# A change to a kernel

A Trainium2 kernel in Tile for eight cores. Each change is traced through the code before it is run; then its result is given, and at the end why.

## The inputs

From the reference program:

~~~python
kernel_name = 'mk_recurrent_d1_jaxref_r4_f56dfe'
_drawn_inputs = setup_float32
def setup_float32(seed: int=0):
    np.random.seed(seed)
    _w = jnp.asarray
    def _L0_attn_setup():
        import jax, jax.numpy as jnp
        import numpy as np
        HEADS = 16
        key = jax.random.key(0)
        ks = jax.random.split(key, 5)
        B, T, D = (2, 512, 512)
        s = 0.02
        return {'x': jax.random.normal(ks[0], (B, T, D), dtype=jnp.float32), 'Wq': jax.random.normal(ks[1], (D, D), dtype=jnp.float32) * s, 'Wk': jax.random.normal(ks[2], (D, D), dtype=jnp.float32) * s, 'Wv': jax.random.normal(ks[3], (D, D), dtype=jnp.float32) * s, 'Wo': jax.random.normal(ks[4], (D, D), dtype=jnp.float32) * s}
    _L0_attn_in = _L0_attn_setup()
    def _L0_ffn_setup():
        import jax, jax.numpy as jnp
        import numpy as np
        LN_EPS = 1e-05
        Q_EPS = 1e-05
        def ternary_quantize(w):
            scale = jnp.mean(jnp.abs(w))
            return jnp.clip(jnp.round(w / (scale + Q_EPS)), -1.0, 1.0)
        def layernorm(x, gamma, beta):
            mu = jnp.mean(x, axis=-1, keepdims=True)
            var = jnp.mean(jnp.square(x - mu), axis=-1, keepdims=True)
            return (x - mu) * jax.lax.rsqrt(var + LN_EPS) * gamma + beta
        key = jax.random.key(0)
        k_x, k_w = jax.random.split(key)
        B, S, D_IN, D_OUT = (4, 512, 512, 512)
        x = jax.random.normal(k_x, (B, S, D_IN), dtype=jnp.float32)
        std = np.sqrt(2.0 / D_OUT).astype(np.float32)
        weight = jax.random.normal(k_w, (D_OUT, D_IN), dtype=jnp.float32) * std
        bias = jnp.zeros((D_OUT,), dtype=jnp.float32)
        ln_gamma = jnp.ones((D_IN,), dtype=jnp.float32)
        ln_beta = jnp.zeros((D_IN,), dtype=jnp.float32)
        return {'x': x, 'weight': weight, 'bias': bias, 'ln_gamma': ln_gamma, 'ln_beta': ln_beta}
    _L0_ffn_in = _L0_ffn_setup()
    _d = {'L0_attn_x': _L0_attn_in['x'], 'L0_attn_Wq': _L0_attn_in['Wq'], 'L0_attn_Wk': _L0_attn_in['Wk'], 'L0_attn_Wv': _L0_attn_in['Wv'], 'L0_attn_Wo': _L0_attn_in['Wo'], 'L0_ffn_weight': _L0_ffn_in['weight'], 'L0_ffn_bias': _L0_ffn_in['bias'], 'L0_ffn_ln_gamma': _L0_ffn_in['ln_gamma'], 'L0_ffn_ln_beta': _L0_ffn_in['ln_beta']}
    _x0 = _d['L0_attn_x']
    _d['L0_attn_x'] = jax.random.normal(jax.random.fold_in(jax.random.key(0), 1), (2, 2048, 512), dtype=_x0.dtype)
    del _x0
    return _d
def setup_float32(seed=0):
    import zlib
    import numpy as np
    out = dict(_drawn_inputs(seed))
    spreads = {'L0_ffn_bias': (0.0, 0.8), 'L0_ffn_ln_gamma': (1.0, 0.6), 'L0_ffn_ln_beta': (0.0, 0.8)}
    factors = {'L0_attn_Wq': 8.0, 'L0_attn_Wk': 8.0}
    for name, (base, spread) in spreads.items():
        noise = np.random.default_rng([zlib.crc32(name.encode()), seed]).standard_normal(out[name].shape)
        drawn = base * np.exp(spread * noise) if base else spread * noise
        out[name] = jnp.asarray(drawn.astype(out[name].dtype))
    for name, factor in factors.items():
        out[name] = (out[name] * factor).astype(out[name].dtype)
    return out
def setup_inputs():
    return {k: jnp.asarray(v).astype(jnp.bfloat16) for k, v in setup_float32(0).items()}
~~~

## The kernel

This version passes the check below.

~~~python
from concourse import bass, mybir
from concourse.replica_groups import get_cc_xor_peer_info
ACT = mybir.ActivationFunctionType
OP = mybir.AluOpType
BF = mybir.dt.bfloat16
F32 = mybir.dt.float32
ENG = mybir.EngineType
N_CORES = 8
GROUPS = [list(range(N_CORES))]
T = 2048
D = 512
P = 128
NT = T // P
DH = 32
CW = 48
VW = 4 * CW
SCALE = 1.0 / (T ** 0.5)
EPS = 1e-5
CHUNKS = [(0, 256), (256, 512), (768, 512), (1280, 512), (1792, 256)]
OWN_TILES = [[0, 4], [1], [2], [3]]
ACT_EVAC = (0, 1)
BG = 0.42
DIRECT = (3, 4)
def input_shard_spec():
    eight = ("core_a", "core_b", "hbm")
    return {
        "L0_attn_x": ("core_a", None, None),
        "L0_attn_Wq": (None, eight),
        "L0_attn_Wk": (None, eight),
        "L0_attn_Wv": (None, eight),
    }
def kernel(tc, ins, outs):
    nc = tc.nc
    x, out = ins["L0_attn_x"], outs[0]
    pid = nc.sync.partition_id()
    grp = nc.sync.snap(pid % 4)
    with (
        tc.sbuf_pool(name="const", bufs=1) as cst,
        tc.sbuf_pool(name="data", bufs=1) as dat,
        tc.sbuf_pool(name="work", bufs=2) as wrk,
        tc.sbuf_pool(name="probs", bufs=12) as prb,
        tc.sbuf_pool(name="hold", bufs=3) as hld,
        tc.psum_pool(name="ps_s", bufs=2) as ps_s,
        tc.psum_pool(name="ps_a", bufs=1) as ps_a,
        tc.psum_pool(name="ps_m", bufs=2) as ps_m,
    ):
        def bank(shape, dt, name):
            return ps_m.tile(shape, dt, name=name, tag="bank")
        def evac(on_act, dst, src):
            if on_act:
                nc.scalar.copy(dst, src)
            else:
                nc.vector.tensor_copy(dst, src)
        def own_of(i):
            k = next(k for k, m in enumerate(OWN_TILES) if i in m)
            r0 = sum(CHUNKS[m][1] // 4 for m in OWN_TILES[k] if m < i)
            return k, r0, CHUNKS[i][1] // 4
        xown = [dat.tile([P, D], BF, name=f"xown{k}") for k in range(4)]
        ends = x[:, :, :].rearrange("o (q r) d -> (o q) r d", r=256)[0:8:7, bass.ds(grp * 64, 64), :]
        nc.sync.dma_start(out=xown[0][:], in_=ends)
        for i in (1, 2, 3):
            t0, w = CHUNKS[i]
            src = x[0:1, t0:t0 + w, :][:, bass.ds(grp * P, P), :].rearrange("o p d -> (o p) d")
            nc.sync.dma_start(out=xown[i][:], in_=src)
        wsb = {}
        for name in ("Wk", "Wq", "Wv"):
            w = cst.tile([P, 4, 64], BF, name=f"w_{name}")
            nc.scalar.dma_start(out=w[:], in_=ins[f"L0_attn_{name}"][:, :].rearrange("(k p) c -> p k c", p=P))
            wsb[name] = w
        fw = cst.tile([P, 4, D], BF, name="fw")
        nc.sync.dma_start(out=fw[:], in_=ins["L0_ffn_weight"][:, :].rearrange("(k p) c -> p k c", p=P))
        wo = cst.tile([P, 4, D], BF, name="wo")
        gb = cst.tile([8, P], BF, name="gb")
        brow = cst.tile([1, D], BF, name="brow")
        def late_loads():
            nc.sync.dma_start(out=gb[0:4, :], in_=ins["L0_ffn_ln_gamma"][:].rearrange("(k p) -> k p", p=P))
            nc.sync.dma_start(out=gb[4:8, :], in_=ins["L0_ffn_ln_beta"][:].rearrange("(k p) -> k p", p=P))
            nc.sync.dma_start(out=brow[:], in_=ins["L0_ffn_bias"][:].rearrange("(o d) -> o d", o=1))
            nc.sync.dma_start(out=wo[:], in_=ins["L0_attn_Wo"][:, :].rearrange("(k p) c -> p k c", p=P))
        half = cst.tile([P, 4], F32, name="half")
        nc.gpsimd.memset(half[:], -0.5)
        idn = cst.tile([P, P], BF, name="idn")
        nc.gpsimd.memset(idn[:], 1.0)
        nc.gpsimd.affine_select(out=idn[:], in_=idn[:], pattern=[[-1, P]], base=0, channel_multiplier=1,
                                compare_op=OP.is_equal, fill=0.0)
        ones = cst.tile([1, P], BF, name="ones")
        nc.vector.memset(ones[:], 1.0)
        warm = cst.tile([1, 1], F32, name="warm")
        nc.scalar.activation(warm[:], half[0:1, 0:1], ACT.Exp)
        V = cst.tile([P, NT, VW], BF, name="V")
        fil = cst.tile([P, D], BF, name="fil")
        nc.vector.memset(fil[:], 0.0)
        hm = cst.tile([P, 2], F32, name="hm")
        nc.gpsimd.memset(hm[:], 0.0)
        for h in range(2):
            for b in range(2):
                nc.gpsimd.memset(hm[64 * b + 32 * h:64 * b + 32 * h + 32, h:h + 1], 1.0)
        ones_f = cst.tile([P, P], F32, name="ones_f")
        hot = cst.tile([P, 80], BF, name="hot")
        ind = cst.tile([64, NT], BF, name="ind")
        def late_constants():
            nc.gpsimd.memset(V[:].rearrange("p j (c e) -> p (j c) e", e=CW)[:, :, DH:CW], 1.0)
            nc.gpsimd.memset(ones_f[:], 1.0)
            nc.gpsimd.memset(hot[:], 0.0)
            nc.gpsimd.memset(hot[:, 15:48:32], 1.0)
            nc.gpsimd.memset(ind[:], 1.0)
            for m in (0, 32):
                d = ind[m:m + 32, :]
                nc.gpsimd.affine_select(out=d, in_=d, pattern=[[-1, NT]], base=-1, channel_multiplier=1,
                                        compare_op=OP.is_ge, fill=0.0)
        def spin(n):
            ps = bank([P, D], F32, "spin")
            for _ in range(n):
                nc.tensor.matmul(ps[:], lhsT=fil[:, 0:P], rhs=fil[:], start=True, stop=True)
        stt = [cst.tile([P, 6], F32, name=f"st{k}") for k in range(4)]
        mv = [cst.tile([P, 2], F32, name=f"mv{k}") for k in range(4)]
        rs = [cst.tile([P, 1], F32, name=f"rs{k}") for k in range(4)]
        xn = [dat.tile([P, D], BF, name=f"xn{k}") for k in range(4)]
        xoT = [dat.tile([P, 4, P], BF, name=f"xoT{k}") for k in range(4)]
        def stats(k):
            nc.vector.bn_stats(stt[k][:], xown[k][:])
            nc.vector.bn_aggr(mv[k][:], stt[k][:])
            nc.vector.tensor_scalar_add(rs[k][:], mv[k][:, 1:2], EPS)
            nc.gpsimd.tensor_tensor(rs[k][:], rs[k][:], half[:, 0:1], op=OP.pow)
        def norm(k):
            nc.vector.tensor_scalar(xn[k][:], xown[k][:], mv[k][:, 0:1], rs[k][:, 0:1], OP.subtract, OP.mult)
        def tr_own(k):
            tp = bank([P, 4, P], BF, "tp")
            for d in range(4):
                nc.tensor.transpose(tp[:, d, :], xn[k][:, d * P:(d + 1) * P], idn[:])
            yield 0.3
            evac(True, xoT[k][:], tp[:])
        def send(dst, src, **pattern):
            cc, sems = link
            sem = sems.pop(0)
            inc = cc.remote_dma_broadcast_einops(dst, src, remote_sem=sem, **pattern)
            cc.wait_inc(sem, inc, acquire=[dst])
        def gather(got, rows):
            cc, sems = link
            sem = sems.pop(0)
            for arm in tc.SwitchCoreId([ENG.Pool], n=128):
                rank = arm.logical % N_CORES
                to = [get_cc_xor_peer_info(arm.logical ^ rank ^ r, r, node_id_4=arm.node_id_4) for r in range(N_CORES)]
                if rank:
                    cc.remote_dma(got[rows, rank, :], got[rows, 0, :], remote_sem=sem, pid=to[rank].peer_pid,
                                  routing_id=to[rank].peer_routing_id, dma_engine_mask=to[rank].peer_dma_mask)
                else:
                    total = sum(bin(to[r].peer_dma_mask).count("1") for r in range(1, N_CORES))
                    cc.wait_inc(sem, total, acquire=[got[rows, :, :]])
        xg = [dat.tile([P, N_CORES, 4, w // 4], BF, name=f"xg{i}") for i, (t0, w) in enumerate(CHUNKS)]
        def share(i):
            k, r0, n = own_of(i)
            send(xg[i][:], xoT[k][:, :, r0:r0 + n], repeat="R p k f -> S p R k f")
        qT, kT = {}, {}
        def proj_kq(i, name):
            t0, w = CHUNKS[i]
            ps = bank([P, 4, w // 4], F32, "proj")
            for k in range(4):
                for b in range(2):
                    nc.tensor.matmul(ps[64 * b:64 * b + 64, :, :], lhsT=wsb[name][:, k, :],
                                     rhs=xg[i][:, 4 * b:4 * b + 4, k, :], start=k == 0, stop=k == 3,
                                     tile_position=(0, 64 * b), skip_group_check=True)
                yield w * 0.00055
            src = ps[:].rearrange("p g f -> p (g f)")
            if name == "Wk":
                kT[i] = dat.tile([P, w], BF, name=f"k{i}")
                evac(i in ACT_EVAC, kT[i][:], src)
            else:
                qT[i] = [dat.tile([P, w], BF, name=f"q{i}{h}") for h in range(2)]
                for h in range(2):
                    if h == 0 and i in ACT_EVAC:
                        nc.scalar.activation(qT[i][h][:], src, ACT.Copy, scale=hm[:, h:h + 1])
                    else:
                        nc.vector.tensor_scalar(qT[i][h][:], src, hm[:, h:h + 1], None, OP.mult)
        def proj_v(i, part=0):
            t0, w = CHUNKS[i]
            n = w // 4
            per = P // n
            ps = bank([P, 2, 2, 64], F32, "vps")
            for a in range(2):
                for b in range(2):
                    for k in range(4):
                        for u in range(per):
                            g = (2 * part + a) * per + u
                            nc.tensor.matmul(ps[u * n:(u + 1) * n, a, b, :], lhsT=xg[i][:, 4 * b + g, k, :],
                                             rhs=wsb["Wv"][:, k, :], start=k == 0, stop=k == 3,
                                             tile_position=(0, u * n), skip_group_check=True)
                    yield 0.16
            j = t0 // P + 2 * part
            dst = V[:, j:j + 2, :].rearrange("p j (c e) -> p (j c) e", e=CW)[:, :, 0:DH]
            nc.vector.tensor_scalar_mul(dst, ps[:].rearrange("p a b (h e) -> p (a b h) e", e=DH), 0.5)
        def key_tile(j):
            for i, (t0, w) in enumerate(CHUNKS):
                if t0 <= j * P < t0 + w:
                    return i, (j * P - t0) // P
        mine = [dat.tile([P, 2, w], BF, name=f"mine{i}") for i, (t0, w) in enumerate(CHUNKS)]
        acc, probs, held, onorm = {}, {}, {}, {}
        def make_bins(i):
            t0, w = CHUNKS[i]
            segs = [(j, max(0, j * P - t0), w - max(0, j * P - t0)) for j in range((t0 + w) // P)]
            first = segs[:1]
            diag = [s for s in segs[1:] if s[0] * P >= t0]
            full = [s for s in segs[1:] if s[0] * P < t0]
            bins = []
            for s in first + diag + full:
                for b in bins:
                    if sum(q[2] for q in b) + s[2] <= 512:
                        b.append(s)
                        break
                else:
                    bins.append([s])
            return bins
        BINS = [make_bins(i) for i in range(len(CHUNKS))]
        def scores(i, q, h):
            t0, w = CHUNKS[i]
            b = BINS[i][q]
            sc = ps_s.tile([P, 2, 512], F32, name="sc")
            at = 0
            for (j, off, n) in b:
                kp, ka = key_tile(j)
                for c in range(2):
                    r = slice(64 * c, 64 * c + 64)
                    nc.tensor.matmul(sc[:, c, at:at + n], lhsT=kT[kp][r, ka * P:(ka + 1) * P],
                                     rhs=qT[i][h][r, off:off + n], start=True, stop=True, tile_position=(64 * c, 0))
                at += n
            pt = prb.tile([P, 2, 512], BF, name="pt")
            nc.scalar.activation(pt[:, :, 0:at], sc[:, :, 0:at], ACT.Exp, scale=SCALE)
            at = 0
            for (j, off, n) in b:
                if j * P >= t0:
                    d = pt[:, :, at:at + P]
                    nc.gpsimd.affine_select(out=d, in_=d, pattern=[[0, 2], [1, P]], base=0,
                                            channel_multiplier=-1, compare_op=OP.is_ge, fill=1.0)
                at += n
            probs[i, q, h] = pt
        def masked(dst, i, a, start):
            j = CHUNKS[i][0] // P + a
            nc.tensor.matmul(dst, lhsT=ind[:, j:j + 1].broadcast_to([64, P]), rhs=vtot[:], start=start, stop=True,
                             skip_group_check=True)
        def values(i, q, h):
            t0, w = CHUNKS[i]
            b = BINS[i][q]
            nb = w // 256
            first = q == 0 and h == 0
            last = q == len(BINS[i]) - 1 and h == 1
            if first:
                acc[i] = ps_a.tile([P, 2, 512], F32, name="acc")
            pt = probs.pop((i, q, h))
            if last and i in DIRECT:
                for a in range(w // P):
                    masked(acc[i][:, a // 2, (a % 2) * VW:(a % 2 + 1) * VW], i, a, False)
            fresh = set(range(nb)) if first else set()
            at = 0
            for z, (j, off, n) in enumerate(b):
                for bt in range(2):
                    c = 2 * bt + h
                    for a in range(off // P, w // P):
                        c0 = (a % 2) * VW + c * CW
                        s0 = at + a * P - off
                        nc.tensor.matmul(acc[i][:, a // 2, c0:c0 + CW], lhsT=pt[:, bt, s0:s0 + P],
                                         rhs=V[:, j, c * CW:(c + 1) * CW], start=a // 2 in fresh,
                                         stop=last and z == len(b) - 1, skip_group_check=True)
                        fresh.discard(a // 2)
                at += n
            if last:
                if i in DIRECT:
                    normalise(i, acc.pop(i)[:, 0:nb, 0:2 * VW])
                else:
                    hd = hld.tile([P, 2, 2 * VW], F32, name="held")
                    nc.vector.tensor_copy(hd[:, 0:nb, :], acc.pop(i)[:, 0:nb, 0:2 * VW])
                    held[i] = hd
        def add_masked(i):
            nb = CHUNKS[i][1] // 256
            h = held.pop(i)
            for z in range(nb):
                ps = bank([P, 2 * VW], F32, "mps")
                for a in range(2):
                    masked(ps[:, a * VW:(a + 1) * VW], i, 2 * z + a, True)
                yield 0.2
                nc.vector.tensor_tensor(h[:, z, :], h[:, z, :], ps[:], OP.add)
            normalise(i, h[:, 0:nb, :])
        def normalise(i, src):
            t0, w = CHUNKS[i]
            nb = w // 256
            s = src.rearrange("p z (c e) -> p z c e", e=CW)
            rec = wrk.tile([P, 2, 8], F32, name="rec")
            nc.vector.reciprocal(rec[:, 0:nb, :].unsqueeze(3), s[:, :, :, DH:DH + 1])
            o = wrk.tile([P, 4, 2, 2, 64], BF, name="o")
            for z in range(nb):
                ot = o[:, 2 * z:2 * z + 2, :, :, :].rearrange("p a b u e -> p (a b) u e")
                nc.vector.tensor_tensor(ot[:, :, 0, :].rearrange("p c (h e) -> p c h e", e=DH),
                                        s[:, z, :, 0:DH].rearrange("p (c h) e -> p c h e", h=2),
                                        rec[:, z, :].rearrange("p (c h) -> p c h", h=2).unsqueeze(3)
                                        .broadcast_to([P, 4, 2, DH]), OP.mult)
            oo = o[:, 0:w // P, :, :, :].rearrange("p a b u e -> p (a b) u e")
            nc.vector.tensor_copy(oo[:, :, 1, :], oo[:, :, 0, :])
            onorm[i] = o
        recvs = [dat.tile([P, N_CORES, w // 4], BF, name=f"recv{i}") for i, (t0, w) in enumerate(CHUNKS)]
        gots = [dat.tile([P, N_CORES, D], BF, name=f"got{k}") for k in range(4)]
        def swap(i):
            t0, w = CHUNKS[i]
            n = w // 4
            o = onorm.pop(i)
            tp = bank([P, 2, w], BF, "tp")
            for a in range(w // P):
                for b in range(2):
                    nc.tensor.transpose(tp[:, b, a * P:(a + 1) * P], o[:, a, b, :, :].rearrange("p u e -> p (u e)"), idn[:])
                yield 0.16
            nc.vector.tensor_copy(mine[i][:], tp[:])
            send(recvs[i][:], mine[i][:].rearrange("p b (g f) -> p (b g) f", f=n), rearrange="R p S f -> S p R f")
        vtot = cst.tile([64, VW], BF, name="vtot")
        def tile_sums():
            ps = bank([64, VW], F32, "vs")
            for j in range(NT):
                nc.tensor.matmul(ps[:], lhsT=hot[:, 15 - j:79 - j], rhs=V[:, j, :], start=j == 0, stop=j == NT - 1)
                if j % 4 == 3:
                    yield 0.4
            nc.vector.tensor_copy(vtot[:], ps[:])
            nc.vector.tensor_tensor(vtot[32:64, :], ps[32:64, :], vtot[32:64, :], OP.subtract)
        wqT = cst.tile([P, 4, D], BF, name="wqT")
        wgT = cst.tile([P, 4, D], BF, name="wgT")
        gbT = cst.tile([P, 8], F32, name="gbT")
        betaB = cst.tile([P, 4, P], BF, name="betaB")
        bias2 = cst.tile([P, D], F32, name="bias2")
        wqn = cst.tile([P, 4, D], BF, name="wqn")
        tot = cst.tile([P, 1], F32, name="tot")
        cc2 = cst.tile([P, 4], F32, name="cc2")
        fwf = fw[:].rearrange("p k c -> p (k c)")
        def weight_sum():
            nc.scalar.activation(wqn[:].rearrange("p k c -> p (k c)"), fwf, ACT.Abs, accum_out=tot[:])
        def quantize():
            ps = bank([P, 1], F32, "totp")
            nc.tensor.matmul(ps[:], lhsT=ones_f[:], rhs=tot[:], start=True, stop=True)
            thr = cst.tile([P, 2], F32, name="thr")
            c = 0.5 / (D * D)
            nc.vector.tensor_scalar(thr[:, 0:1], ps[:], c, 0.5 * EPS, OP.mult, OP.add)
            nc.vector.tensor_scalar(thr[:, 1:2], ps[:], -c, -0.5 * EPS, OP.mult, OP.add)
            lo = cst.tile([P, 4 * D], BF, name="lo")
            nc.vector.tensor_scalar(lo[:], fwf, thr[:, 1:2], None, OP.is_lt)
            wqf = wqn[:].rearrange("p k c -> p (k c)")
            nc.vector.tensor_scalar(wqf, fwf, thr[:, 0:1], None, OP.is_gt)
            nc.vector.tensor_tensor(wqf, wqf, lo[:], OP.subtract)
        def gate_terms():
            tg = bank([P, 8], BF, "tg")
            nc.tensor.transpose(tg[:], gb[:], idn[0:8, 0:8])
            yield 0.1
            nc.vector.tensor_copy(gbT[:], tg[:])
            nc.vector.tensor_copy(betaB[:], gbT[:, 4:8].unsqueeze(2).broadcast_to([P, 4, P]))
            den = cst.tile([P, 4], F32, name="den2")
            for k in range(4):
                nc.vector.tensor_scalar(den[:, k:k + 1], mv[k][:, 1:2], 1.0 + EPS, EPS * EPS, OP.mult, OP.add)
            nc.vector.reciprocal(den[:], den[:])
            for k in range(4):
                nc.vector.scalar_tensor_tensor(cc2[:, k:k + 1], mv[k][:, 1:2], EPS, den[:, k:k + 1],
                                               op0=OP.add, op1=OP.mult)
            root = cst.tile([P, 4], F32, name="root")
            nc.gpsimd.memset(root[:], 0.5)
            nc.gpsimd.tensor_tensor(cc2[:], cc2[:], root[:], op=OP.pow)
        def quant_tr(k0):
            tp = bank([P, 2, D], BF, "tp")
            for k in range(2):
                for a in range(4):
                    nc.tensor.transpose(tp[:, k, a * P:(a + 1) * P], wqn[:, a, (k0 + k) * P:(k0 + k + 1) * P], idn[:])
                yield 0.3
            nc.vector.tensor_copy(wqT[:, k0:k0 + 2, :], tp[:])
        def gate_bias():
            ps = bank([P, D], F32, "bps")
            nc.tensor.matmul(ps[:], lhsT=ones[:], rhs=brow[:], start=True, stop=False)
            for k in range(4):
                nc.tensor.matmul(ps[:], lhsT=betaB[:, k, :], rhs=wqT[:, k, :], start=False, stop=k == 3)
                yield 0.27
            nc.vector.tensor_copy(bias2[:], ps[:])
            for k in range(4):
                nc.vector.tensor_scalar(wgT[:, k, :], wqT[:, k, :], gbT[:, k:k + 1], None, OP.mult)
        gate = [cst.tile([P, D], F32, name=f"gate{k}") for k in range(4)]
        def make_gate(a):
            ps = bank([P, D], F32, "hps")
            for k in range(4):
                nc.tensor.matmul(ps[:], lhsT=xoT[a][:, k, :], rhs=wgT[:, k, :], start=k == 0, stop=k == 3)
                yield 0.27
            h = wrk.tile([P, D], F32, name="h")
            nc.vector.scalar_tensor_tensor(h[:], ps[:], cc2[:, a:a + 1], bias2[:], op0=OP.mult, op1=OP.add)
            th = wrk.tile([P, D], F32, name="th")
            nc.scalar.activation(th[:], h[:], ACT.Tanh, scale=0.5)
            nc.vector.scalar_tensor_tensor(gate[a][:], th[:], 1.0, h[:], op0=OP.add, op1=OP.mult)
        def deliver(i):
            t0, w = CHUNKS[i]
            own, r0, n = own_of(i)
            rows = slice(r0, r0 + n)
            recv, got = recvs[i], gots[own]
            ps = [bank([P, D], F32, "ops") for u in range(2)]
            for k in range(4):
                for u in range(2):
                    r = slice(64 * u, 64 * u + 64)
                    nc.tensor.matmul(ps[u][rows, :], lhsT=recv[r, 2 * k + u, :], rhs=wo[r, k, :], start=k == 0,
                                     stop=k == 3, tile_position=(64 * u, r0), skip_group_check=True)
                yield 0.27
            sg = wrk.tile([P, D], F32, name="sg")
            nc.vector.tensor_copy(sg[rows, :], ps[0][rows, :])
            nc.vector.tensor_tensor(sg[rows, :], ps[1][rows, :], sg[rows, :], OP.add)
            nc.vector.tensor_tensor(sg[rows, :], sg[rows, :], gate[own][rows, :], OP.mult)
            nc.vector.tensor_tensor(got[rows, 0, :], sg[rows, :], xown[own][rows, :], OP.add)
            gather(got, rows)
            for b in range(2):
                dst = out[b, t0:t0 + w, :].rearrange("(g i) d -> i g d", g=4)
                nc.sync.dma_start(out=dst, in_=got[rows, 4 * b:4 * b + 4, :])
        order = [(i, q) for i in range(len(CHUNKS)) for q in range(len(BINS[i]))]
        u0 = [2 * order.index((i, 0)) for i in range(len(CHUNKS))]
        tasks, done, state = [], set(), {"now": 0, "budget": 0.0, "cur": None}
        def task(name, at, f, *a):
            tasks.append((name, at, f, a))
        def call(f):
            f()
            return iter(())
        def step():
            if state["cur"] is None:
                for t in tasks:
                    if t[1] <= state["now"]:
                        tasks.remove(t)
                        state["cur"] = (t[0], t[2](*t[3]))
                        break
                else:
                    return False
            name, gen = state["cur"]
            try:
                state["budget"] -= next(gen)
            except StopIteration:
                done.add(name)
                state["cur"] = None
                return False
            return True
        def background():
            state["budget"] = min(state["budget"] + BG, BG)
            while state["budget"] > 0 and step():
                pass
        def finished(*names):
            for n in names:
                while n not in done:
                    if state["cur"] is None:
                        t = next(t for t in tasks if t[0] == n)
                        tasks.remove(t)
                        state["cur"] = (t[0], t[2](*t[3]))
                    step()
                if state["cur"] and state["cur"][0] == n:
                    state["cur"] = None
        def run(*gens):
            for g in gens:
                for _ in g:
                    pass
        task("v1", 2, proj_v, 1, 0)
        task("v1b", 2, proj_v, 1, 1)
        task("k2", 3, proj_kq, 2, "Wk")
        task("q2", 3, proj_kq, 2, "Wq")
        task("v2", 3, proj_v, 2, 0)
        task("v2b", 3, proj_v, 2, 1)
        task("qa", 3, quant_tr, 0)
        task("qb", 3, quant_tr, 2)
        task("k3", u0[2] + 2, proj_kq, 3, "Wk")
        task("q3", u0[2] + 2, proj_kq, 3, "Wq")
        task("v3", u0[2] + 2, proj_v, 3, 0)
        task("v3b", u0[2] + 2, proj_v, 3, 1)
        task("gt", u0[2] + 2, gate_terms)
        task("gb", u0[2] + 4, gate_bias)
        task("g0", u0[2] + 2, make_gate, 0)
        task("v4", u0[2] + 9, proj_v, 4)
        task("sums", u0[3], tile_sums)
        task("m0", u0[3] + 2, add_masked, 0)
        task("m1", u0[3] + 3, add_masked, 1)
        task("k4", u0[3] + 4, proj_kq, 4, "Wk")
        task("s0", u0[3] + 6, swap, 0)
        task("m2", u0[3] + 7, add_masked, 2)
        task("s1", u0[3] + 7, swap, 1)
        task("g1", u0[3] + 8, make_gate, 1)
        task("s2", u0[3] + 9, swap, 2)
        task("q4", u0[3] + 9, proj_kq, 4, "Wq")
        task("d0", u0[3] + 12, deliver, 0)
        task("g2", u0[3] + 12, make_gate, 2)
        task("d1", u0[3] + 14, deliver, 1)
        task("g3", u0[3] + 14, make_gate, 3)
        task("d2", u0[3] + 18, deliver, 2)
        task("s3", u0[4] + 6, swap, 3)
        task("d3", u0[4] + 11, deliver, 3)
        blank = [gots[k][:, r, :] for k in range(4) for r in range(1, N_CORES)]
        queue = []
        def drain(keep):
            for _ in range(2):
                if len(queue) <= keep:
                    return
                i, q, h = queue[0]
                if (q, h) == (0, 0):
                    if i and len(queue) < keep + 3 and state["now"] < 2 * len(order):
                        return
                if i and q == 0 and h == 0:
                    finished(*(n for n in (f"v{i}", f"v{i}b") if any(t[0] == n for t in tasks) or
                               state["cur"] and state["cur"][0] == n))
                if i in DIRECT and q == len(BINS[i]) - 1:
                    finished("sums")
                values(*queue.pop(0))
        link = [None, None]
        shared = [t[:] for t in (*xg, *recvs, *gots)]
        with (
            tc.manual_schedule(engines={ENG.PE, ENG.DVE, ENG.Activation, ENG.Pool}),
            tc.collective(replica_groups=GROUPS, shared_outs=shared, sems=15) as cc,
        ):
            link[:] = cc, list(cc.sems)
            late_constants()
            spin(14)
            stats(0)
            stats(1)
            norm(0)
            run(tr_own(0))
            share(0)
            norm(1)
            run(tr_own(1))
            share(1)
            spin(7)
            weight_sum()
            stats(2)
            stats(3)
            norm(2)
            norm(3)
            run(proj_kq(0, "Wk"), proj_kq(0, "Wq"))
            run(tr_own(2))
            share(2)
            late_loads()
            for z, (i, q) in enumerate(order):
                for h in range(2):
                    state["now"] = 2 * z + h
                    if q == 0 and h == 0 and i > 1:
                        finished(f"k{i}", f"q{i}")
                    scores(i, q, h)
                    queue.append((i, q, h))
                    background()
                    if blank and i == 2 and q > 3:
                        for _ in range(3):
                            if blank:
                                nc.gpsimd.memset(blank.pop(), 0.0)
                    if z == 0 and h == 1:
                        run(tr_own(3))
                        share(3)
                        share(4)
                        run(proj_v(0), proj_kq(1, "Wk"), proj_kq(1, "Wq"))
                        quantize()
                    drain(4)
            state["now"] += 1
            finished(*(t[0] for t in list(tasks)))
            while queue:
                drain(0)
            run(swap(4), deliver(4))
~~~

## The check

Each version is built for the chip and then run in the instruction-level simulator with its race detector on. The run must end, and the outputs must be finite and agree with the reference within bounds. A version can fail by a data race, a semaphore race, a deadlock, NaN or inf, wrong values, a read of memory that it has not written, or a refusal by the build. The simulator fills memory that was never written with NaN and refuses most reads of bytes that still belong to an earlier tile. Tile gives a tile its slot at its first write; tiles of one tag take their slots in the order in which the code first writes them, while other ready work may be reordered; a deadlock over slots is found when the kernel is built.

## Change 1, to the kernel above

~~~diff
--- before.py
+++ after.py
@@ -62,13 +62,13 @@
             t0, w = CHUNKS[i]
             src = x[0:1, t0:t0 + w, :][:, bass.ds(grp * P, P), :].rearrange("o p d -> (o p) d")
             nc.sync.dma_start(out=xown[i][:], in_=src)
+        fw = cst.tile([P, 4, D], BF, name="fw")
+        nc.scalar.dma_start(out=fw[:], in_=ins["L0_ffn_weight"][:, :].rearrange("(k p) c -> p k c", p=P))
         wsb = {}
         for name in ("Wk", "Wq", "Wv"):
             w = cst.tile([P, 4, 64], BF, name=f"w_{name}")
             nc.scalar.dma_start(out=w[:], in_=ins[f"L0_attn_{name}"][:, :].rearrange("(k p) c -> p k c", p=P))
             wsb[name] = w
-        fw = cst.tile([P, 4, D], BF, name="fw")
-        nc.sync.dma_start(out=fw[:], in_=ins["L0_ffn_weight"][:, :].rearrange("(k p) c -> p k c", p=P))
         wo = cst.tile([P, 4, D], BF, name="wo")
         gb = cst.tile([8, P], BF, name="gb")
         brow = cst.tile([1, D], BF, name="brow")
@@ -235,6 +235,7 @@
             probs[i, q, h] = pt
         def masked(dst, i, a, start):
             j = CHUNKS[i][0] // P + a
+            dst = dst.rearrange("p (c e) -> p c e", e=CW)[:, :, 0:DH + 1]
             nc.tensor.matmul(dst, lhsT=ind[:, j:j + 1].broadcast_to([64, P]), rhs=vtot[:], start=start, stop=True,
                              skip_group_check=True)
         def values(i, q, h):
@@ -277,7 +278,9 @@
                 for a in range(2):
                     masked(ps[:, a * VW:(a + 1) * VW], i, 2 * z + a, True)
                 yield 0.2
-                nc.vector.tensor_tensor(h[:, z, :], h[:, z, :], ps[:], OP.add)
+                hz = h[:, z, :].rearrange("p (c e) -> p c e", e=CW)[:, :, 0:DH + 1]
+                mz = ps[:].rearrange("p (c e) -> p c e", e=CW)[:, :, 0:DH + 1]
+                nc.vector.tensor_tensor(hz, hz, mz, OP.add)
             normalise(i, h[:, 0:nb, :])
         def normalise(i, src):
             t0, w = CHUNKS[i]
@@ -308,15 +311,16 @@
                 yield 0.16
             nc.vector.tensor_copy(mine[i][:], tp[:])
             send(recvs[i][:], mine[i][:].rearrange("p b (g f) -> p (b g) f", f=n), rearrange="R p S f -> S p R f")
-        vtot = cst.tile([64, VW], BF, name="vtot")
+        vtot = cst.tile([64, 4, DH + 1], BF, name="vtot")
         def tile_sums():
-            ps = bank([64, VW], F32, "vs")
+            ps = bank([64, 4, DH + 1], F32, "vs")
             for j in range(NT):
-                nc.tensor.matmul(ps[:], lhsT=hot[:, 15 - j:79 - j], rhs=V[:, j, :], start=j == 0, stop=j == NT - 1)
+                nc.tensor.matmul(ps[:], lhsT=hot[:, 15 - j:79 - j], rhs=V[:, j, :].rearrange("p (c e) -> p c e", e=CW)[:, :, 0:DH + 1],
+                                 start=j == 0, stop=j == NT - 1)
                 if j % 4 == 3:
                     yield 0.4
             nc.vector.tensor_copy(vtot[:], ps[:])
-            nc.vector.tensor_tensor(vtot[32:64, :], ps[32:64, :], vtot[32:64, :], OP.subtract)
+            nc.vector.tensor_tensor(vtot[32:64, :, :], ps[32:64, :, :], vtot[32:64, :, :], OP.subtract)
         wqT = cst.tile([P, 4, D], BF, name="wqT")
         wgT = cst.tile([P, 4, D], BF, name="wgT")
         gbT = cst.tile([P, 8], F32, name="gbT")
@@ -453,31 +457,26 @@
         task("q2", 3, proj_kq, 2, "Wq")
         task("v2", 3, proj_v, 2, 0)
         task("v2b", 3, proj_v, 2, 1)
-        task("qa", 3, quant_tr, 0)
-        task("qb", 3, quant_tr, 2)
+        task("g1", 8, make_gate, 1)
         task("k3", u0[2] + 2, proj_kq, 3, "Wk")
         task("q3", u0[2] + 2, proj_kq, 3, "Wq")
         task("v3", u0[2] + 2, proj_v, 3, 0)
         task("v3b", u0[2] + 2, proj_v, 3, 1)
-        task("gt", u0[2] + 2, gate_terms)
-        task("gb", u0[2] + 4, gate_bias)
-        task("g0", u0[2] + 2, make_gate, 0)
         task("v4", u0[2] + 9, proj_v, 4)
-        task("sums", u0[3], tile_sums)
-        task("m0", u0[3] + 2, add_masked, 0)
-        task("m1", u0[3] + 3, add_masked, 1)
-        task("k4", u0[3] + 4, proj_kq, 4, "Wk")
-        task("s0", u0[3] + 6, swap, 0)
-        task("m2", u0[3] + 7, add_masked, 2)
-        task("s1", u0[3] + 7, swap, 1)
-        task("g1", u0[3] + 8, make_gate, 1)
-        task("s2", u0[3] + 9, swap, 2)
-        task("q4", u0[3] + 9, proj_kq, 4, "Wq")
-        task("d0", u0[3] + 12, deliver, 0)
-        task("g2", u0[3] + 12, make_gate, 2)
-        task("d1", u0[3] + 14, deliver, 1)
+        task("sums", u0[2] + 12, tile_sums)
+        task("m0", u0[3] - 1, add_masked, 0)
+        task("m1", u0[3], add_masked, 1)
+        task("s0", u0[3] + 2, swap, 0)
+        task("s1", u0[3] + 3, swap, 1)
+        task("m2", u0[3] + 6, add_masked, 2)
+        task("g2", u0[3] + 6, make_gate, 2)
+        task("d0", u0[3] + 7, deliver, 0)
+        task("s2", u0[3] + 8, swap, 2)
+        task("d1", u0[3] + 10, deliver, 1)
+        task("k4", u0[3] + 10, proj_kq, 4, "Wk")
+        task("q4", u0[3] + 10, proj_kq, 4, "Wq")
         task("g3", u0[3] + 14, make_gate, 3)
-        task("d2", u0[3] + 18, deliver, 2)
+        task("d2", u0[3] + 15, deliver, 2)
         task("s3", u0[4] + 6, swap, 3)
         task("d3", u0[4] + 11, deliver, 3)
         blank = [gots[k][:, r, :] for k in range(4) for r in range(1, N_CORES)]
@@ -504,7 +503,9 @@
         ):
             link[:] = cc, list(cc.sems)
             late_constants()
-            spin(14)
+            late_loads()
+            weight_sum()
+            spin(11)
             stats(0)
             stats(1)
             norm(0)
@@ -513,16 +514,15 @@
             norm(1)
             run(tr_own(1))
             share(1)
+            quantize()
             spin(7)
-            weight_sum()
             stats(2)
             stats(3)
+            run(proj_kq(0, "Wk"), proj_kq(0, "Wq"))
             norm(2)
             norm(3)
-            run(proj_kq(0, "Wk"), proj_kq(0, "Wq"))
-            run(tr_own(2))
+            run(quant_tr(0), tr_own(2))
             share(2)
-            late_loads()
             for z, (i, q) in enumerate(order):
                 for h in range(2):
                     state["now"] = 2 * z + h
@@ -531,16 +531,13 @@
                     scores(i, q, h)
                     queue.append((i, q, h))
                     background()
-                    if blank and i == 2 and q > 3:
-                        for _ in range(3):
-                            if blank:
-                                nc.gpsimd.memset(blank.pop(), 0.0)
+                    if blank and z:
+                        nc.vector.memset(blank.pop(), 0.0)
                     if z == 0 and h == 1:
-                        run(tr_own(3))
+                        run(proj_v(0), quant_tr(2), tr_own(3))
                         share(3)
                         share(4)
-                        run(proj_v(0), proj_kq(1, "Wk"), proj_kq(1, "Wq"))
-                        quantize()
+                        run(proj_kq(1, "Wk"), proj_kq(1, "Wq"), gate_terms(), gate_bias(), make_gate(0))
                     drain(4)
             state["now"] += 1
             finished(*(t[0] for t in list(tasks)))
~~~

### Trace

**Step 1. Hunks.**
- `fw` load: moves from the sync queue to the scalar queue, ahead of `wsb`.
- `masked`: `dst` becomes a [P,4,33] view with step 48 in PSUM.
- `add_masked`: adds only columns 0..32 of each 48-column group.
- `vtot` and the `vs` bank: [64,4,33] instead of [64,192].
- - Tasks: `qa`, `qb`, `gt`, `gb`, `g0` go; `g1`, `sums`, `m*`, `s0` to `s2`, `d0` to `d2`, `k4`, `q4`, `g2` get new times or places.
- Prologue: `late_loads`, `weight_sum`, `quantize`, `quant_tr(0)` come early; `proj_kq(0)` goes before `norm(2)`.
- Loop: `blank` memsets move from Pool, three per step, to DVE, one per step from z=1. At z=0, h=1, `quant_tr(2)`, `gate_terms`, `gate_bias` and `make_gate(0)` run inline.

**Step 2. `fw` and early quantisation.** Who writes each operand first? `fw` is loaded before `weight_sum`. `ones_f` is set in `late_constants()`, called first. `tot` comes from the Abs pass. `quantize` follows `tr_own(1)`: PE multiplies `ones_f` by `tot`, DVE reads `totp`, then overwrites `wqn`, which the Abs pass wrote. Those are tracked dependencies on tiles. Every write precedes its read in program order.

**Step 3. Shapes in `tile_sums`.** `ps` is 4*33*4 = 528 bytes per partition, inside one bank. The rhs is `V[:, j, :]` seen as [P,4,33] and the output is [64,4,33]; lhsT is `hot[:, 15-j:79-j]`, 15:79 for j=0 and 0:64 for j=15, inside 80 columns. The subtraction uses partitions 32:64 in all operands, with one PSUM input. Legal.

**Step 4. `masked` and the columns it leaves.** In `add_masked` a bank holds 8 groups of 48 columns; columns 33..47 of each are never written. Is any of them read? `mz` takes `[:, :, 0:DH + 1]`, giving [P,8,33], and `hz` matches it. The second `start=True` in the bank clears bits over the bank, not data, and the first slice is already complete, so its sums stand. In the DIRECT case `start=False` adds to columns that earlier value matmuls wrote, since `masked` runs only at the last bin. `normalise` reads `0:DH` and `DH:DH+1` only. `hd` copies all 384 columns of `acc`, which the 48-wide value matmuls fill. No unwritten column is read.

**Step 5. Time base.** Bins per chunk: 1, 5, 9, 13, 8, which is 36 entries and 72 values of `now`. `u0` = 0, 2, 12, 30, 56.

**Step 6. `sums` at 24.** It reads V tiles 0..15. Could tile 14 be missing? `v3`, `v3b` are eligible at 14, `v4` at 21, and all stand before `sums` in the list. `step` takes the first eligible entry, so even a backlog runs them first. `finished("k3","q3")` at 30 forces only the named tasks or completes the current one. `v4` writes j=14,15 from `xg[4]`, sent at `now`=1. Closed by `for t in tasks`.

**Step 7. `held`.** `drain` pops item 5 at `now`=5, so `held[0]` exists at 29. Item 12 is held back until 18, items 10 and 11 going at 14 and 15, so `held[1]` exists by 15. The later items of chunk 2 pop at lag 4: item 29 goes at 33. `m2` starts at 36 or later, so `held.pop(2)` finds it.

**Step 8. `o` slots, two buffers.** Writers in order: `m0`, `m1`, then `m2`. Slot 0 must be freed by `s0` first. List order is `m0`, `m1`, `s0`, `s1`, `m2`, so both are free. `normalise(3)` occurs when item 55 pops at 59, and `s2` was eligible at 38. If `s2` lagged, `o1` is still free thanks to `s1`. `normalise(4)` comes after `finished` of all tasks, including `s3`. `s3` at 62 follows 59. No slot cycle.

**Step 9. Gates.** `make_gate(0)` needs `wgT`, `bias2`, `cc2`. `quant_tr(0)` ran before the loop and `quant_tr(2)` at `now`=1, so all of `wqT` is written; `gate_terms` writes `gbT`, `betaB`, `cc2` from `mv[0..3]`, with stats 2 and 3 done; `gb` and `brow` come from the early `late_loads`. `g1` at 8 precedes `d1`, `g2` precedes `d2`, `g3` stands before `d3`, and each `s` stands before its `d`.

**Step 10. The `bank` tag.** At `now`=1 no task is current, because the earliest is at 2, so the inline runs cannot interleave with a half-run task. In the prologue the order is proj Wk, proj Wq, tp (quant), tp (own 2). The first tp needs Wk's bank, freed by ACT; the second needs Wq's, freed by ACT and by a DVE op now placed before `norm(2)`. That DVE op waits for `xg[0]`, which peers send after `tr_own(0)` only. No wait points backwards.

**Step 11. Pool and cross-core waits.** `gate_terms` puts a memset and a `pow` on Pool behind `share(3)` and `share(4)`. If Pool blocks there, do peers' sends depend on them? The sends need `xoT[3]` and `xoT[0]`, both evacuated before. Semaphores: 5 shares, 5 swaps and 5 gathers make 15, popped in the same program order on every core.

**Step 12. `blank` on DVE.** 28 entries, one at each `now` from 2 to 29; the last is `gots[0]` r=1 at 29. The earliest reader or remote writer is `d0`, at 37 or later. On rank 0, what orders a peer's remote write after this DVE memset? A peer gathers only after its PE read `recvs[0]`, which includes rank 0's send. That send reads `mine[0]`, written by a DVE copy in `swap(0)`, at 32 or later, behind all memsets on DVE. The strict FIFO of VectorE, as the Trainium skill gives it, and the completion wait on that copy carry the order to the peer. Formerly Pool's own order carried it; the chain now goes through DVE and is whole. Later gathers come after the first swap as well. On other ranks the output DMA reads zeros written on the same tile, a local dependency. The code of the ready signals is not printed, but the data chain does not rest on it.

**Step 13. Space.** `vtot` shrinks and no tile is added.

**Step 14. Weighing.** No fault was found. The riskiest new access is the DVE memset of `gots` against peers' gathers, closed by `nc.vector.tensor_copy(mine[i][:], tp[:])` before `send`. Next is the narrow `masked` output, closed by the matching `mz` slice. The forecast is that the version will pass.

Verdict before the run: it passes the check (chance of passing: 87 in 100).

### Result

The version passed the check.

## Why change 1 passed

A near version failed with a data race:

~~~text
concourse.bass_interp.WorkerRaceCondition: Worker process crashed during simulation: 1 (exit code 1)
Worker 1 raised bass_rust.RaceCondition: Multi-core race on got0_195: prior op issued by core 0, current op issued by core 3 (detected on core 0)
WRITE(got0_195) without proper synchronization with prior op WRITE(got0_195) which is core 0 Pool instruction #72, but this WRITE is only synchronized with core 0 Pool instructions through #46.
Prior Instruction I-1039 :  PL Memset out=[dt.bfloat16@got0_195_set+1536:[[4096, 128], [1, 512]]] mode=Const constant=0  layer=timed_kernel
[cut]
~~~

From that version to this one:

~~~diff
--- before.py
+++ after.py
@@ -532,8 +532,6 @@
                     queue.append((i, q, h))
                     background()
-                    if blank and i == 2 and q > 3:
-                        for _ in range(3):
-                            if blank:
-                                nc.gpsimd.memset(blank.pop(), 0.0)
+                    if blank and z:
+                        nc.vector.memset(blank.pop(), 0.0)
                     if z == 0 and h == 1:
                         run(proj_v(0), quant_tr(2), tr_own(3))
~~~

The weak point is peers' `gather` writes into rank 0's `gots` with nothing that orders them behind rank 0's zero fill. In the near version the fill was `nc.gpsimd.memset(blank.pop(), 0.0)`, starting at `i == 2 and q > 3`. The message reports Pool #72, with core 3 ordered only through #46. Its offset 1536 is 3*512, row r=3 of `gots[0]`, which core 3 writes; that is the 26th pop. So #46 is likely chunk 2's last `affine_select`, just before the memsets.

The change moves `s0` to `u0[3] + 2`, now 32. The first chunk-3 mask made after the fill, at (3, 1), reaches PE only when item 32 pops at 37, so an early swap sends without any tie to those memsets. In the old kernel `s0` stood at 36, behind `sums` and `k4`, so PE had likely read such masked probabilities first.

Here `nc.vector.memset(blank.pop(), 0.0)` runs once per step, 28 times, at now 2 to 29. `nc.vector.tensor_copy(mine[i][:], tp[:])` follows on the same engine, whose queue the Trainium skill calls strict FIFO. `send` reads `mine[0]`, and a peer gathers only after reading `recvs[0]`, so the order reaches it. The rule comes from the code and the message: a remote write must be ordered behind the owner's memset, here by the DVE copy of `mine[0]` that follows the memsets and the send that reads it.

The trace in hindsight. The forecast was right. Step 12 decided it: the DVE memsets, then the `mine[0]` copy, then the send. One clause there is false: "Formerly Pool's own order carried it"; the near run shows core 3 ordered with Pool only through #46, and the old protection was likely PE's reading of masked probabilities before a later swap. Step 7 is false in "pops item 5 at `now`=5": item 1 pops then, and `held[0]` still exists long before 29. Bins 1, 5, 9, 13, 8, the `u0` values, the 28 memsets and the 15 semaphores recount correctly. The pass settles the doubt over the unprinted ready signals for the simulator only; a chip was not run.

To carry over. When sends are scheduled earlier, check that each local fill of a buffer that peers write precedes, on the producing engine or through data, the send that lets the peers write. Pool memsets are not ordered by standing earlier in the code if that chain has no wait for them or for a later Pool compute instruction, and no explicit drain of Pool.
